# A change to a kernel

A Trainium2 kernel in Tile. Each change is traced through the code before it is run; then its result is given, and at the end why.

## The reference

~~~python
import numpy as np
import jax
import jax.numpy as jnp
def _softmax(x, axis=-1):
    return jax.nn.softmax(x, axis=axis)
def _gelu(x):
    return jax.nn.gelu(x, approximate=True)
def _silu(x):
    return jax.nn.silu(x)
def _sigmoid(x):
    return jax.nn.sigmoid(x)
def _layernorm(x, axis=-1, eps=1e-5):
    m = jnp.mean(x, axis=axis, keepdims=True)
    v = jnp.var(x, axis=axis, keepdims=True)
    return (x - m) / jnp.sqrt(v + eps)
def _scatter_add(tgt, idx, src, axis=0):
    return tgt.at[idx].add(src)
def _segment_sum(src, seg, n):
    return jax.ops.segment_sum(src, seg, n)
kernel_name = 'mk_adj_ffn_d1_adj_256_a23c91'
def setup_inputs(seed: int = 0):
    np.random.seed(seed)
    _w = jnp.asarray
    def _rec_inputs():
        import jax
        import jax.numpy as jnp
        _gk = jax.random.key(seed)
        x = -0.000929 + 1 * jax.random.normal(jax.random.fold_in(_gk, 1), (4096, 256), jnp.float32)
        _w = (1.0 + jnp.arange(4096, dtype=jnp.float32)) ** -0.5
        _w = _w / _w.mean()
        _pij = jnp.clip(0.0078125 * _w[:, None] * _w[None, :], 0.0, 1.0)
        _a = jax.random.uniform(jax.random.fold_in(_gk, 2), (4096, 4096)) < _pij
        adj = _a.astype(jnp.int32)
        return x, adj
    x, adj = _rec_inputs()
    def _L0_gnn_setup():
        import jax, jax.numpy as jnp
        import numpy as np
        N, IN_DIM, OUT_DIM, HEADS = (4096, 256, 256, 4)
        HEAD_DIM = OUT_DIM // HEADS
        NEG_INF = -9000000000000000.0
        LN_EPS = 1e-05
        key = jax.random.key(seed)
        ks = jax.random.split(key, 8)
        x = jax.random.normal(ks[0], (N, IN_DIM), dtype=jnp.float32)
        adj = jax.random.randint(ks[1], (N, N), 0, 2, dtype=jnp.int32)
        W = jax.random.normal(ks[2], (HEADS, IN_DIM, HEAD_DIM), dtype=jnp.float32) * (1.0 / np.sqrt(IN_DIM))
        a1 = jax.random.normal(ks[3], (HEADS, HEAD_DIM), dtype=jnp.float32) * (1.0 / np.sqrt(2 * HEAD_DIM))
        a2 = jax.random.normal(ks[4], (HEADS, HEAD_DIM), dtype=jnp.float32) * (1.0 / np.sqrt(2 * HEAD_DIM))
        Wr = jax.random.normal(ks[5], (IN_DIM, OUT_DIM), dtype=jnp.float32) * (1.0 / np.sqrt(IN_DIM))
        br = jax.random.normal(ks[6], (OUT_DIM,), dtype=jnp.float32) * 0.01
        gamma = jnp.ones((OUT_DIM,), dtype=jnp.float32)
        beta = jnp.zeros((OUT_DIM,), dtype=jnp.float32)
        return {'x': x, 'adj': adj, 'W': W, 'a1': a1, 'a2': a2, 'Wr': Wr, 'br': br, 'gamma': gamma, 'beta': beta}
    _L0_gnn_all = _L0_gnn_setup()
    _L0_gnn_in = {k: v for k, v in _L0_gnn_all.items() if k in ('W', 'a1', 'a2', 'Wr', 'br', 'gamma', 'beta', )}
    del _L0_gnn_all
    def _L0_ffn_setup():
        import jax, jax.numpy as jnp
        import numpy as np
        TOP_K = 2
        key = jax.random.key(seed)
        ks = jax.random.split(key, 4)
        B, L, D, H, E = (8, 4096, 256, 1024, 8)
        s = 0.02
        return {'x': jax.random.normal(ks[0], (B, L, D), jnp.float32), 'Wg': jax.random.normal(ks[1], (D, E), jnp.float32) * s, 'bg': jnp.zeros((E,), jnp.float32), 'W1': jax.random.normal(ks[2], (E, D, H), jnp.float32) * s, 'b1': jnp.zeros((E, H), jnp.float32), 'W2': jax.random.normal(ks[3], (E, H, D), jnp.float32) * s, 'b2': jnp.zeros((E, D), jnp.float32)}
    _L0_ffn_all = _L0_ffn_setup()
    _L0_ffn_in = {k: v for k, v in _L0_ffn_all.items() if k in ('Wg', 'bg', 'W1', 'b1', 'W2', 'b2', )}
    del _L0_ffn_all
    return {
        "x": x,
        "adj": adj,
        "L0_gnn_W": _L0_gnn_in["W"],
        "L0_gnn_a1": _L0_gnn_in["a1"],
        "L0_gnn_a2": _L0_gnn_in["a2"],
        "L0_gnn_Wr": _L0_gnn_in["Wr"],
        "L0_gnn_br": _L0_gnn_in["br"],
        "L0_gnn_gamma": _L0_gnn_in["gamma"],
        "L0_gnn_beta": _L0_gnn_in["beta"],
        "L0_ffn_Wg": _L0_ffn_in["Wg"],
        "L0_ffn_bg": _L0_ffn_in["bg"],
        "L0_ffn_W1": _L0_ffn_in["W1"],
        "L0_ffn_b1": _L0_ffn_in["b1"],
        "L0_ffn_W2": _L0_ffn_in["W2"],
        "L0_ffn_b2": _L0_ffn_in["b2"],
    }
def reference(x, adj, L0_gnn_W, L0_gnn_a1, L0_gnn_a2, L0_gnn_Wr, L0_gnn_br, L0_gnn_gamma, L0_gnn_beta, L0_ffn_Wg, L0_ffn_bg, L0_ffn_W1, L0_ffn_b1, L0_ffn_W2, L0_ffn_b2):
    import jax
    import jax.numpy as jnp
    def _L0_gnn_ref(x, adj, W, a1, a2, Wr, br, gamma, beta):
        import jax, jax.numpy as jnp
        import numpy as np
        N, IN_DIM, OUT_DIM, HEADS = (4096, 256, 256, 4)
        HEAD_DIM = OUT_DIM // HEADS
        NEG_INF = -9000000000000000.0
        LN_EPS = 1e-05
        h = jnp.einsum('nd,hdk->hnk', x, W)
        s_col = jnp.einsum('hnk,hk->hn', h, a1)
        s_row = jnp.einsum('hnk,hk->hn', h, a2)
        e = jax.nn.leaky_relu(s_row[:, :, None] + s_col[:, None, :], negative_slope=0.2)
        e = jnp.where(adj[None, :, :] > 0, e, NEG_INF)
        att = jax.nn.softmax(e, axis=-1)
        h_prime = jnp.einsum('hij,hjk->hik', att, h)
        out = jnp.transpose(h_prime, (1, 0, 2)).reshape(N, OUT_DIM)
        residual = x @ Wr + br
        y = jax.nn.elu(out) + residual
        mu = jnp.mean(y, axis=-1, keepdims=True)
        var = jnp.var(y, axis=-1, keepdims=True)
        return gamma * (y - mu) / jnp.sqrt(var + LN_EPS) + beta
    def _L0_ffn_ref(x, Wg, bg, W1, b1, W2, b2):
        import jax, jax.numpy as jnp
        import numpy as np
        TOP_K = 2
        B, L, D = x.shape
        E = W1.shape[0]
        xf = x.reshape(-1, D)
        gate_logits = xf @ Wg + bg
        top_w, top_i = jax.lax.top_k(gate_logits, TOP_K)
        top_w = jax.nn.softmax(top_w, axis=-1)
        w_dense = jnp.sum(jax.nn.one_hot(top_i, E, dtype=xf.dtype) * top_w[..., None], axis=1)
        out = jnp.zeros_like(xf)
        for e in range(E):
            h = jax.nn.gelu(xf @ W1[e] + b1[e], approximate=False)
            out = out + w_dense[:, e:e + 1] * (h @ W2[e] + b2[e])
        return out.reshape(B, L, D)
    x = x + _L0_gnn_ref(_layernorm(x, axis=-1), adj, L0_gnn_W, L0_gnn_a1, L0_gnn_a2, L0_gnn_Wr, L0_gnn_br, L0_gnn_gamma, L0_gnn_beta)
    x = x + _L0_ffn_ref((_layernorm(x, axis=-1))[None], L0_ffn_Wg, L0_ffn_bg, L0_ffn_W1, L0_ffn_b1, L0_ffn_W2, L0_ffn_b2)[0]
    return x
~~~

## The kernel

This version passes the check below. Parts that the changes do not touch are left out, as marked.

~~~python
from contextlib import ExitStack
from functools import partial
import concourse.bass as bass
import concourse.tile as tile
from concourse import bass_isa, mybir
from concourse._compat import with_exitstack
from concourse.bass import ts
from concourse.masks import make_identity
F32 = mybir.dt.float32
I32 = mybir.dt.int32
BF16 = mybir.dt.bfloat16
AF = mybir.ActivationFunctionType
OP = mybir.AluOpType
AX = mybir.AxisListType
PSUM = bass.MemoryType.PSUM
P = 128
EPS = 1e-5
SLOPE = 0.2
# ... lines 19 to 21 left out
CH = P
TT = 2 * CH
WT = 3 * CH
WARM = 37
LIST = 36 * CH
# ... lines 27 to 49 left out
):
    nc = tc.nc
    N, D = x.shape
    H, _, K = W.shape
    E, _, F = W1.shape
    NT = N // P
    DC = D // P
    FC = F // P
    B = 512
    NB = N // B
    HB = 2
    R = HB * B
    NR = N // R
    EARLY = -(-(2 * (N - R) - E * (TT - 1)) // TT)
# ... lines 64 to 66 left out
    LAG = 6
    W_1, W_2, ID, FIRST, RW = D, D + 1, D + 2, D + 3, D + 4
    TB = B // P
    HK = H * K
    Q = 32
    const = ctx.enter_context(tc.tile_pool(name="const", bufs=1))
    small = ctx.enter_context(tc.tile_pool(name="small", bufs=3))
    ident = const.tile([P, P], F32)
    make_identity(nc, ident)
    made = nc.cur_bb.bb.instructions[-1]
    lists = nc.dram_tensor("lists", [E * LIST, RW], F32, kind="Internal").ap()
    parts = nc.dram_tensor("parts", [NB, H, B], F32, kind="Internal").ap()
    residual = nc.dram_tensor("residual", [N, D], F32, kind="Internal").ap()
# ... lines 80 to 95 left out
    before = const.tile([P, P], BF16)
# ... lines 97 to 104 left out
        nc.vector.tensor_scalar(before, ahead, 0.0, None, op0=OP.is_gt)
# ... lines 106 to 109 left out
    def rstd_of(var, n, part=1.0):
        v = small.tile([P, n], F32, tag="v", name="v")
        nc.vector.tensor_scalar(v, var, part, EPS, op0=OP.mult, op1=OP.add)
# ... lines 113 to 122 left out
    def root_of(var, n, part=1.0, steps=3):
        v = small.tile([P, n], F32, tag="v", name="v")
        nc.vector.tensor_scalar(v, var, part, EPS, op0=OP.mult, op1=OP.add)
# ... lines 126 to 130 left out
        for _ in range(steps):
# ... lines 132 to 135 left out
    def moments(src):
        mv = small.tile([P, TB, 2], F32, tag="mv", name="mv")
# ... lines 138 to 142 left out
    def sums_of(name):
        return small.tile([P, TB], F32, tag=name, name=name)
    def spread(src, total, junk):
        off = sums_of("off")
# ... lines 147 to 154 left out
    moe = ctx.enter_context(tc.tile_pool(name="moe", bufs=1))
    fin = ctx.enter_context(tc.tile_pool(name="fin", bufs=1))
    ps = ctx.enter_context(tc.tile_pool(name="ps", bufs=1, space=PSUM))
    gam = fin.tile([P, D], F32)
    bet = fin.tile([P, D], F32)
    hbar = fin.tile([P, H // 2], F32)
    home = [fin]
    def large(name):
        return home[0].tile([P, TB, D], F32, tag="large", name=name, bufs=3)
    def first_large(name):
        return fin.tile([P, TB, D], F32, tag="first", name=name, bufs=2)
    def loaded(name):
        return fin.tile([P, TB, D], F32, tag="loaded", name=name, bufs=2)
    def residuals(name):
        return fin.tile([P, TB, D], F32, tag="residual", name=name, bufs=1)
    def bank(shape, name):
        return ps.tile(shape, F32, tag="bank", name=name, bufs=3)
    tiny = fin.tile([P, 1], F32)
    nc.vector.memset(tiny, TINY)
    xr0 = moe.tile([CH, 2, RW], F32)
    w10 = moe.tile([P, DC, F], F32)
    b1r = moe.tile([E * FC, P], F32)
# ... lines 177 to 183 stand in the diff
        return plans[0].tile(shape, dtype, name=name, bufs=1)
    def tables(tag, width):
        return {
            "expert": moe_tile(f"expert{tag}", [P, width]),
            "mark": moe_tile(f"mark{tag}", [P, width]),
            "own": moe_tile(f"own{tag}", [P, width, E]),
            "place": moe_tile(f"place{tag}", [P, width]),
            "rows": moe_tile(f"rows{tag}", [P, width]),
# ... lines 192 to 194 left out
            "parts": 3 if tag == "w" else 2,
            "upto": moe_tile(f"upto{tag}", [P, E]),
        }
    def whole(name, n, least):
        more = moe_tile(f"more{name}", [P, E, KT])
        less = moe_tile(f"less{name}", [P, E])
        nc.vector.tensor_scalar(less, n, least, None, op0=OP.subtract)
        nc.vector.tensor_tensor(
            more, less.unsqueeze(2).to_broadcast([P, E, KT]),
# ... lines 204 to 235 left out
            nc.vector.tensor_reduce(t["rows"], past, AX.X, OP.add)
            nc.vector.tensor_tensor(place, place, t["rows"], OP.add)
        nc.vector.tensor_scalar(place, place, float(TT), None, op0=OP.mult)
        nc.vector.tensor_tensor(past, own, n.unsqueeze(1).to_broadcast(wide), OP.mult)
        nc.vector.tensor_reduce(t["rows"], past, AX.X, OP.add)
        nc.vector.tensor_tensor(t["rows"], t["rows"], place, OP.subtract)
# ... lines 242 to 263 left out
    def plan_rest():
# ... lines 265 to 295 left out
            spare = moe_tile(f"spare{name}", [CH, width, t["parts"]])
# ... lines 297 to 315 left out
        for e in range(E):
            end = nc.values_load(
                ends[0:1, e : e + 1], engines=[mybir.EngineType.Pool],
                min_val=e * LIST, max_val=e * LIST + N,
                skip_runtime_bounds_check_because="a list holds each token at most once",
# ... lines 321 to 325 left out
    def after(ins, other, reason):
        tc.add_manual_dep(
            ins, other.name,
# ... lines 329 to 332 left out
    def queue(ins):
        if last[0] is not None:
            tc.add_manual_dep(
                ins.ins, last[0],
                mybir.DependencyInfo(
                    mybir.DependencyClass.NoSync, mybir.DependencyReason.DATA
                ),
# ... lines 340 to 349 stand in the diff
            t["int"][0:1, row, i : i + 1], engines=[mybir.EngineType.SP],
            min_val=0, max_val=top, skip_runtime_bounds_check_because=why,
        )
    def load_rows_of(t, i, xr):
        rows = t["parts"] * CH
        first = entry(t, 1, i, E * LIST - WT)
        ins = nc.sync.dma_start(
            xr, lists[bass.ds(first, rows), :].rearrange("(c p) d -> p c d", p=CH)
        ).ins
        for i in listed:
            after(ins, i, "rows of the tile")
    def load_blocks_of(t, i, xb, known):
        first = entry(t, 1, i, E * LIST - WT)
        rows = lists[bass.ds(first, t["parts"] * CH), :]
        begun = [nc.sync.dma_start(known, rows[:, D:].rearrange("(c p) d -> p c d", p=CH))]
        for c in range(DC):
# ... lines 366 to 370 left out
        for ins in begun:
# ... lines 372 to 376 left out
    with ExitStack() as layer:
        gat = layer.enter_context(tc.tile_pool(name="gat", bufs=1))
        wall = gat.tile([P, DC, HK + 2 * H], F32)
        wr = gat.tile([P, DC, D], F32)
        brm = gat.tile([P, D], F32)
        ab = large("ab").rearrange("p t d -> p (t d)")[:, : 2 * HK]
        ab = ab.rearrange("p (s k) -> p s k", s=2)
        nc.scalar.dma_start(ab[:, 0], over_partitions(a1, HK))
        nc.scalar.dma_start(ab[:, 1], over_partitions(a2, HK))
        for c in range(DC):
            nc.scalar.dma_start(
                wall[:, c, :HK].rearrange("p (h k) -> p h k", h=H),
                W[:, ts(c, P), :].rearrange("h p k -> p h k"),
            )
        nc.scalar.dma_start(wr, Wr.rearrange("(c p) d -> p c d", p=P))
        nc.scalar.dma_start(brm, over_partitions(br, D))
        def rest_of_loads():
            nc.gpsimd.dma_start(wg[:, :, :E], Wg.rearrange("(c p) e -> p c e", p=P))
            nc.gpsimd.dma_start(bgb, over_partitions(bg, E))
            nc.gpsimd.dma_start(gam, over_partitions(gamma, D))
            nc.gpsimd.dma_start(bet, over_partitions(beta, D))
# ... lines 398 to 404 stand in the diff
                pr = large("wa").rearrange("p t d -> p (t d)")[:, : 2 * HK]
                pr = pr.rearrange("p (s k) -> p s k", s=2)
                nc.vector.tensor_tensor(
                    pr, wall[:, c : c + 1, :HK].to_broadcast([P, 2, HK]), ab, OP.mult
                )
                nc.vector.tensor_reduce(
                    wall[:, c, HK:], pr.rearrange("p s (h k) -> p (s h) k", h=H), AX.X, OP.add
                )
            sq = gat.tile([P, DC, H], F32)
            nc.vector.tensor_tensor(sq, wall[:, :, HK : HK + H], wall[:, :, HK : HK + H], OP.mult)
            pl = bank([P, H], "plim")
            for c in range(DC):
# ... lines 417 to 422 stand in the diff
                flag, wide, 0.5 * SPREAD, None, op0=OP.is_gt
            ).ins
        er0 = gat.tile([P, HB, H, B], F32)
        er1 = gat.tile([P, HB, H, B], F32)
        first_masks = er1[:, 0].rearrange("p h r -> p (h r)").bitcast(BF16)
        first_masks = first_masks.rearrange("p (t r) -> p t r", t=TB)
        first_adj = er1[:, 1].rearrange("p h r -> p (h r)").bitcast(I32)
        first_adj = first_adj.rearrange("p (t r) -> p t r", t=2)
        ha = gat.tile([P, NT, HK], F32)
        unit = gat.tile([P, NT, H, HB + 1], F32)
        nc.gpsimd.memset(unit, 0.0)
        sums = gat.tile([P, DC, NB], F32)
        eb = gat.tile([P, NT, H], F32)
        acc = [
            [
                ps.tile([P, B], F32, tag=f"acc{half}{i}", name=f"acc{half}{i}")
                for i in range(H // 2)
            ]
            for half in range(HB)
        ]
        den = ps.tile([P, B], F32, tag="den")
        nc.vector.memset(den, 0.0)
        turned = {}
        def warm_up(n):
            idle = acc[1][1]
            for i in range(n):
                nc.tensor.matmul(
                    idle, all1, all1[:, :1].to_broadcast([P, B]), start=(i == 0), stop=(i == n - 1)
                )
        def rows_loaded(b):
            xb = loaded("xb")
            if b == 0:
                for t in range(TB):
                    nc.sync.dma_start(xb[:, t, :], x[ts(t, P), :])
            else:
                nc.sync.dma_start(xb, rows_of(x, b))
            return xb
        def measured(b, xb=None):
            if xb is None:
# ... lines 462 to 494 stand in the diff
                marks[f"turned{b}"] = nc.scalar.activation(
# ... lines 496 to 502 stand in the diff
            here = slice(b * TB, (b + 1) * TB)
# ... lines 504 to 545 stand in the diff
            if apart:
                nc.scalar.activation(eb[:, here, :], cols, AF.Exp, scale=1.0 - SLOPE)
                nc.vector.tensor_scalar(turn, rows, 0.0, None, op0=OP.max)
                nc.scalar.activation(part, part, AF.Exp, scale=SLOPE - 1.0)
# ... lines 550 to 555 stand in the diff
            cols, rows = sc[:, :, :H], sc[:, :, H:]
            phs = [acc[t // 2][t % 2][:, : HK + 2 * H] for t in range(TB)]
            for t in range(TB):
                for c in range(DC):
                    nc.tensor.matmul(
# ... lines 561 to 570 stand in the diff
            )
            nc.scalar.activation(part, part, AF.Exp, scale=SLOPE - 1.0)
            store_parts(0, part, nc.sync)
            ed = unit[:, :TB, :, 1]
            nc.scalar.activation(ed, cols, AF.Exp, scale=SLOPE)
            nc.scalar.activation(eb[:, :TB, :], cols, AF.Exp, scale=1.0 - SLOPE)
        def factor_first():
            ed = unit[:, :TB, :, 1]
            phs = [acc[t // 2][t % 2][:, : HK + 2 * H] for t in range(TB)]
            for t in range(TB):
                marks["h"] = nc.vector.tensor_tensor(
                    ha[:, t, :].rearrange("p (h k) -> p h k", h=H),
                    phs[t][:, :HK].rearrange("p (h k) -> p h k", h=H),
                    ed[:, t].unsqueeze(2).to_broadcast([P, H, K]), OP.mult,
                ).ins
        def residual_first():
            rb = residuals("rb")
            for t in range(0, TB, 2):
                pr = bank([P, 2, D], "pr")
                for k in range(2):
                    for c in range(DC):
                        nc.tensor.matmul(
                            pr[:, k, :], turned[0][:, c, ts(t + k, P)], wr[:, c, :],
                            start=(c == 0), stop=(c == DC - 1),
                        )
                nc.vector.tensor_tensor(
                    rb[:, t : t + 2, :], pr, brm.unsqueeze(1).to_broadcast([P, 2, D]), OP.add
                )
# ... lines 599 to 605 stand in the diff
                parts[b].rearrange("h (t p) -> h t p", p=P),
                sp,
            )
        def load_rows(er, b, n, queue_of):
            queue_of.dma_start(
                er.rearrange("p s h r -> p (s h r)"), over_partitions(parts[b], n * H * B)
            )
        def mean_of_h():
            xm = small.tile([P, DC], F32, tag="xm", name="xm", bufs=1)
            nc.vector.tensor_reduce(xm, sums, AX.X, OP.add)
            nc.vector.tensor_scalar(xm, xm, 1.0 / N, None, op0=OP.mult)
# ... lines 617 to 626 stand in the diff
            nc.sync.dma_start(
                at,
                adjT[j * P : (j + n) * P, rows.start : rows.stop].rearrange(
                    "(t p) i -> p t i", p=P
                ),
            )
            return at
        def rows_of_head(w, j, half, h):
            for g in range(K // Q):
                here = h % 2 * K + g * Q
                queue(nc.tensor.matmul(
                    acc[half][h // 2][here : here + Q, :],
                    ha[:, j, h * K + g * Q : h * K + (g + 1) * Q], w[half][h],
                    start=(j == 0), stop=(j == NT - 1),
                ))
        def weights_of_head(w, j, half, h):
            here = PLACE[h] * Q
            queue(nc.tensor.matmul(
                den[here : here + HB, :], unit[:, j, h, 1 - half : 1 - half + HB], w[half][h],
# ... lines 646 to 662 stand in the diff
                nc.vector.reciprocal(z[:, :, h : h + 2], pd[:, :, PLACE[h] : PLACE[h] + 2, :HB])
            return z
        def list_rows(xe, y, total, junk):
            off, square = spread(y, total, junk)
            yield
            r = rstd_of(square, TB, 1.0 / D)
            nc.vector.tensor_tensor(off, off, r, OP.mult)
            for t in range(TB):
                nc.scalar.activation(
                    xe[:, t, :D], y[:, t, :], AF.Identity,
                    bias=off[:, t : t + 1], scale=r[:, t : t + 1],
                )
            yield
        def route_rows(b, xe):
            n = xe.shape[1]
            turned_rows = []
            if not ordered[0]:
                yield
            for g in range(0, n, TB):
                xT = large("xT").rearrange("p t d -> p (t d)")
                turned_rows.append(xT.rearrange("p (c i) -> p c i", c=DC))
                for c in range(DC):
                    pt = bank([P, B], "ptx")
# ... lines 686 to 719 left out
            for k in range(2):
# ... lines 721 to 726 left out
                f = small.tile([P, n], F32, tag="first", name="first")
                nc.vector.tensor_reduce(f, o, AX.X, OP.max)
                nc.vector.tensor_tensor(
                    o, o, f.unsqueeze(2).to_broadcast(full), OP.is_equal
# ... lines 731 to 737 left out
            nc.vector.tensor_tensor(d, m[:, 1, :], m[:, 0, :], OP.subtract)
            th = small.tile([P, n], F32, tag="th", name="th")
            nc.scalar.activation(th, d, AF.Tanh, scale=0.5)
# ... lines 741 to 743 left out
            nc.vector.tensor_scalar(xe[:, :, W_2], th, 0.5, 0.5, op0=OP.mult, op1=OP.add)
            nc.vector.scalar_tensor_tensor(
                xe[:, :, ID], p1, 0.0, token[:, b * TB : b * TB + n], op0=OP.mult, op1=OP.add
            )
            yield
# ... lines 749 to 754 stand in the diff
                order_of(nc.tensor.matmul(
                    pk[:, t + 1 :, :], all1,
                    on[:, t : t + 1, :].to_broadcast([P, n - t, E]),
                    start=False, stop=(t == n - 1),
                ))
            if not ordered[0]:
                yield
            rank = small.tile(full, F32, tag="rank", name="rank", bufs=2)
            nc.vector.tensor_tensor(
                rank, pk[:, :n], filled.unsqueeze(1).to_broadcast(full), OP.add
            )
            nc.vector.tensor_tensor(filled, filled, pk[:, n], OP.add)
            nc.vector.tensor_tensor(
                oh, oh, rank.unsqueeze(1).to_broadcast([P, 2, n, E]), OP.mult
# ... lines 769 to 771 left out
            at = small.tile([P, 2, n], I32, tag="at", name="at")
            nc.vector.tensor_copy(at, pos)
            if b == 0:
                missed = small.tile([P, 2, E], F32, tag="missed", name="missed", bufs=1)
                nc.vector.tensor_tensor(
                    missed, rank[:, :2], starts.unsqueeze(1).to_broadcast([P, 2, E]),
                    OP.subtract,
# ... lines 779 to 782 left out
                nc.vector.tensor_tensor(
                    missed, token[:, :2].unsqueeze(2).to_broadcast([P, 2, E]), missed,
                    OP.subtract,
                )
                po = bank([CH, E], "po")
                hit = home[0].tile([P, 2, E, CH], BF16, tag="large", name="hit", bufs=3)
                for t in range(2):
                    nc.vector.tensor_tensor(
                        hit[:, t], across.unsqueeze(1).to_broadcast([P, E, CH]),
                        missed[:, t].unsqueeze(2).to_broadcast([P, E, CH]), OP.is_equal,
                    )
# ... lines 794 to 803 stand in the diff
                for k in range(2):
                    ins = nc.gpsimd.indirect_dma_start(
                        lists, bass.IndirectOffsetOnAxis(ap=at[:, k, t : t + 1], axis=0),
                        xe[:, t, :], None,
                    ).ins
                    for i in listed:
                        tc.declare_no_dep(ins, i.name, reason="other places of the lists")
                    listed.append(ins)
# ... lines 812 to 831 stand in the diff
                    a * HB + half, u[:, half], z[:, :, :, half], xe[:, ts(half, TB)]
                )
            yield from route_rows(a * HB, xe)
        def rows_listed():
            return fin.tile([P, HB * TB, RW], F32, tag="xe", name="xe", bufs=1)
        def finish_block(b, u, z, xe):
            xb = loaded("xf")
            nc.scalar.copy(xb, bet.unsqueeze(1).to_broadcast([P, TB, D]))
            nc.gpsimd.dma_start(xb, rows_of(x, b), accum_op=OP.add)
# ... lines 841 to 854 stand in the diff
                    yield
            m = large("m")
            nc.scalar.activation(m, y, AF.Relu, scale=-1.0)
            nc.scalar.activation(m, m, AF.Exp, scale=-1.0)
            yield
            nc.vector.scalar_tensor_tensor(y, y, 0.0, m, op0=OP.max, op1=OP.add)
            total = sums_of("total")
            for t in range(TB):
                nc.vector.scalar_tensor_tensor(
                    y[:, t, :], y[:, t, :], 0.0, rb[:, t, :], op0=OP.add, op1=OP.add,
                    accum_out=total[:, t : t + 1],
                )
            off, square = spread(y, total, m)
            yield
            r = rstd_of(square, TB, 1.0 / D)
            for t in range(TB):
                nc.vector.scalar_tensor_tensor(
                    y[:, t, :], y[:, t, :], off[:, t : t + 1], gam, op0=OP.add, op1=OP.mult
# ... lines 873 to 882 left out
        def loads_of(b, room):
            xb, rb = loaded("xf"), room("rb")
# ... lines 885 to 887 left out
        def sums_out():
            u = fin.tile([P, HB, H // 2, B], F32, tag="u", name="u", bufs=1)
            ud = fin.tile([P, B], F32, tag="ud", name="ud", bufs=1)
# ... lines 891 to 907 left out
        def last_block(b, u, z, given, xe):
            xb, rb = given
            y = large("y")
            for t in range(0, TB, 2):
                pt = bank([P, 2, HK], "ptr")
# ... lines 913 to 926 left out
            ins = nc.vector.tensor_tensor(y, y, rb, OP.add).ins
# ... lines 928 to 931 left out
            mv = moments(y)
# ... lines 933 to 936 left out
            r, _ = root_of(mv[:, :, 1], TB)
# ... lines 938 to 943 left out
            mv = moments(y)
            r, _ = root_of(mv[:, :, 1], TB)
# ... lines 946 to 960 left out
        def load_mask(a, j):
            at = load_adj(gat, range(a * R, (a + 1) * R), j, 1, 3)
            am = gat.tile([P, R], BF16, tag="am", name="am", bufs=3)
            mask_of(at[:, 0], am)
            return am
        def mask_of(at, am):
            nc.scalar.activation(am, at, AF.Relu, scale=2.0)
# ... lines 968 to 970 left out
        marks = {}
# ... lines 972 to 999 left out
        with tc.If(general > 0) as chosen:
            with tc.tile_pool(name="gen", bufs=2) as work:
# ... lines 1002 to 1008 left out
                for b in range(NB):
                    mine = range(b * B, (b + 1) * B)
                    rows, top = er0[:, 0], er0[:, 1]
                    load_rows(er0[:, :1], b, 1, nc.scalar)
                    nc.vector.memset(top, -BIG)
                    for j in range(NT):
                        if j % 2 == 0:
                            at = load_adj(work, mine, j, 2, 2)
                        off = work.tile([P, B], F32, tag="off", name="off", bufs=1)
# ... lines 1018 to 1028 left out
                    nc.vector.scalar_tensor_tensor(
                        mx, mx, SLOPE, mx, op0=OP.mult, op1=OP.max
                    )
                    for j in range(NT):
                        if j % 2 == 0:
                            at = load_adj(work, mine, j, 2, 2)
                        off = work.tile([P, B], F32, tag="off", name="off", bufs=1)
# ... lines 1036 to 1044 left out
                        nc.vector.scalar_tensor_tensor(
                            w, w, SLOPE, w, op0=OP.mult, op1=OP.max
# ... lines 1047 to 1058 left out
                home[0] = fin
        fresh()
        with chosen.Else():
            with tc.tile_pool(name="sep", bufs=2) as work:
                def weigh(er, am, j, halves):
                    these = slice(halves[0], halves[-1] + 1)
                    mask = am.rearrange("p (s r) -> p s r", s=HB)
                    w = [[] for half in range(HB)]
                    for h in range(H):
                        wh = work.tile([P, HB, B], F32, tag="w", name="w", bufs=10)
                        nc.vector.scalar_tensor_tensor(
                            wh[:, these], er[:, these, h], eb[:, j, h : h + 1], mask[:, these],
                            op0=OP.max, op1=OP.min,
                        )
                        for half in range(HB):
                            w[half].append(wh[:, half])
                    return w
                both = list(range(HB))
# ... lines 1077 to 1105 stand in the diff
                            first_tile()
                        if j == 20 and a + 1 < NR:
                            later = ers[(a + 1) % 2]
                            load_rows(later, (a + 1) * HB, HB, nc.scalar)
                    if a == 0:
                        mean_of_h()
                    er = later
# ... lines 1113 to 1118 stand in the diff
        nch = t["parts"]
        if t is early:
            xr, known = early_rows[i], early_rows[i][:, :, D:]
        else:
            xr = work.tile([P, DC, t["parts"] * CH // Q, Q], F32, tag="xr", name="xr")
            known = work.tile([CH, t["parts"], RW - D], F32, tag="known", name="known")
# ... lines 1125 to 1127 left out
        nc.sync.dma_start(b2b, b2[bass.ds(e, 1)].to_broadcast([CH, D]))
        if t is early and i == 0:
            w1 = w10
        else:
            w1 = work.tile([P, DC, F], F32, tag="w1", name="w1")
            load_first(t, i, w1)
        w2 = work.tile([P, FC, D], F32, tag="w2", name="w2")
        nc.sync.dma_start(w2, W2[bass.ds(e, 1)].rearrange("o (c p) d -> p (o c) d", p=P))
        job = {"t": t, "i": i, "xr": xr, "known": known, "w1": w1, "w2": w2, "nch": nch, "b2b": b2b}
        job["last"] = t is rest and i == SURE - 1
# ... lines 1138 to 1140 left out
    def prepare(job):
# ... lines 1142 to 1147 left out
        bias = work.tile([P, FC], F32, tag="bias", name="bias", bufs=3)
        nc.vector.tensor_reduce(bias, bo, AX.X, OP.add)
        bufs, mine = (1, "_last") if job["last"] else (EARLY + LAG, "")
# ... lines 1151 to 1170 left out
        job.update(bias=bias, ids=ids, share=share)
    def turn(job):
# ... lines 1173 to 1178 left out
        xT = work.tile([P, DC, nch * CH], F32, tag="xT", name="xT")
# ... lines 1180 to 1184 left out
        for c in range(DC):
            pt = bank([P, nch * CH], "pt")
# ... lines 1187 to 1194 left out
    def up(job, xT):
        nch = job["nch"]
        hT = work.tile([P, FC, nch * CH], F32, tag="hT", name="hT")
        for f in range(FC):
            tag = ("acc00", "acc01", "acc10")[turns[0] % 3]
            ph = ps.tile([P, nch * CH], F32, tag=tag, name="ph")
# ... lines 1201 to 1212 left out
    def down(job, hT):
        w2, ids, share, nch, b2b = (job[k] for k in ("w2", "ids", "share", "nch", "b2b"))
        b2s = []
        for k in range(nch):
            bufs, mine = (2, "_last") if job["last"] else (4, "")
# ... lines 1218 to 1251 left out
    ordered[0] = True
    u, ud = sums_out()
# ... lines 1254 to 1259 left out
        for half in range(HB):
# ... lines 1261 to 1282 left out
    xT = turn(job)
    for i in range(len(todo)):
# ... lines 1285 to 1289 left out
        if nxt:
            xT = turn(nxt)
# ... lines 1292 to 1320 left out
def kernel(**inputs):
# ... lines 1322 to 1326 left out
    for name in _INS:
# ... lines 1328 to 1330 left out
        args.append(
            nc.dram_tensor(f"in_{name}", a.shape, mybir.dt.from_np(a.dtype), kind="ExternalInput").ap()
# ... lines 1333 to 1338 left out
~~~

## The check

Each version is built for the chip and then run in the instruction-level simulator with its race detector on. The run must end, and the outputs must be finite and agree with the reference within bounds. A version can fail by a data race, a semaphore race, a deadlock, NaN or inf, wrong values, a read of memory that it has not written, or a refusal by the build. The simulator fills memory that was never written with NaN and refuses most reads of bytes that still belong to an earlier tile. Tile gives a tile its slot at its first write; tiles of one tag take their slots in the order in which the code first writes them, while other ready work may be reordered; a deadlock over slots is found when the kernel is built. The race detector takes semaphore waits and drains, with what follows from them, as order. Queue order serves between TensorE's matmuls and transposes, except in the row-tile case below; on another engine it does not order a compute instruction's write after an earlier compute instruction's read, whatever the distance. It also counts as data races, when nothing orders them, two engines on one PSUM bank and 32-partition quadrant, reads included; two matmuls from different row tiles of one tiling mode into one bank and quadrant; and two Pool instructions in which different Q7 cores both read or both write the same 16 partitions, the cores being counted from each operand's start partition. A wait on an engine's compute instruction covers its earlier compute instructions. Most reads of SBUF or PSUM bytes last written under another tensor's name are refused, padding included.

## Change 1, to the kernel above

~~~diff
--- before.py
+++ after.py
@@ -177,7 +177,7 @@
     bT = moe.tile([P, FC, E], F32)
     def turn_biases():
         pb = bank([P, E * FC], "pb")
-        nc.tensor.transpose(pb, b1r, ident[: E * FC, : E * FC])
+        order_of(nc.tensor.transpose(pb, b1r, ident[: E * FC, : E * FC]))
         nc.vector.tensor_copy(bT, pb.rearrange("p (e f) -> p f e", e=E))
     plans = [moe]
     def moe_tile(name, shape, dtype=F32):
@@ -340,10 +340,11 @@
                 reason="the order of the tiles in TensorE",
             )
         last[0] = ins.ins.name
-    ordered = [False]
+    ordered, strict = [False], [False]
     def order_of(ins):
-        if ordered[0]:
+        if ordered[0] or strict[0]:
             queue(ins)
+        return ins.ins
     why = "the table holds nothing else"
     def entry(t, row, i, top):
         return nc.values_load(
@@ -398,7 +399,8 @@
             nc.gpsimd.dma_start(b1r, b1.rearrange("e (c p) -> (e c) p", p=P))
         all1f = gat.tile([P, P], F32)
         nc.vector.memset(all1f, 1.0)
-        limit = gat.tile([P, H], F32)
+        limits = gat.tile([P, 2 * H], F32)
+        limit = limits[:, H:]
         flag = gat.tile([P, 1], I32)
         def scores_weights():
             for c in range(DC):
@@ -417,6 +419,7 @@
                 nc.tensor.matmul(pl, all1f, sq[:, c, :], start=(c == 0), stop=(c == DC - 1))
             r, v = root_of(pl, H, 1.01 * D, steps=1)
             nc.vector.tensor_tensor(limit, v, r, OP.mult)
+            nc.vector.tensor_scalar(limits[:, :H], limit, -1.0, None, op0=OP.mult)
             wide = gat.tile([P, 1], F32)
             nc.vector.tensor_reduce(wide, limit, AX.X, OP.max)
             marks["flag"] = nc.vector.tensor_scalar(
@@ -462,33 +465,26 @@
                 xb = rows_loaded(b)
             mv = moments(xb)
             r, _ = root_of(mv[:, :, 1], TB)
-            off = None
-            if b < 2:
-                off = sums_of("off")
-                marks["off"] = nc.vector.scalar_tensor_tensor(
-                    off, mv[:, :, 0], -1.0, r, op0=OP.mult, op1=OP.mult
-                ).ins
-            return xb, mv, r, off
-        def norm_block(b, found=None):
-            xb, mv, r, off = found or measured(b)
-            pt = [bank([P, B], f"pt{c}") for c in range(DC)]
-            for t in range(TB):
-                xn = fin.tile([P, D], F32, tag="xn", name="xn", bufs=2)
-                if off is not None:
-                    nc.scalar.activation(
-                        xn, xb[:, t, :], AF.Identity, bias=off[:, t : t + 1],
-                        scale=r[:, t : t + 1],
-                    )
-                else:
-                    nc.vector.tensor_scalar(
-                        xn, xb[:, t, :], mv[:, t, 0:1], r[:, t : t + 1],
-                        op0=OP.subtract, op1=OP.mult,
-                    )
-                for c in range(DC):
-                    ins = nc.tensor.transpose(pt[c][:, ts(t, P)], xn[:, ts(c, P)], ident).ins
-                if b == 0 and t % 2:
-                    with tc.issue_after(ins):
-                        warm_up(5 - t)
+            off = sums_of("off")
+            marks["off"] = nc.vector.scalar_tensor_tensor(
+                off, mv[:, :, 0], -1.0, r, op0=OP.mult, op1=OP.mult
+            ).ins
+            return xb, r, off
+        def normal_row(found, t):
+            xb, r, off = found
+            nc.scalar.activation(
+                xb[:, t, :], xb[:, t, :], AF.Identity, bias=off[:, t : t + 1],
+                scale=r[:, t : t + 1],
+            )
+        def turn_row(pt, xb, t):
+            for c in range(DC):
+                ins = order_of(nc.tensor.transpose(
+                    pt[c][:, ts(t, P)], xb[:, t, ts(c, P)], ident
+                ))
+            return ins
+        def banks_turned():
+            return [bank([P, B], f"pt{c}") for c in range(DC)]
+        def keep_turned(b, pt):
             xT = (first_large if b < 2 else large)("xT")
             xT = xT.rearrange("p t d -> p (t d)").rearrange("p (c i) -> p c i", c=DC)
             for c in range(DC):
@@ -496,7 +492,30 @@
                     xT[:, c, :], pt[c], AF.Copy, accum_out=sums[:, c, b : b + 1]
                 ).ins
             turned[b] = xT
+        def norm_block(b, found=None):
+            found = found or measured(b)
+            pt = banks_turned()
+            for t in range(TB):
+                normal_row(found, t)
+                ins = turn_row(pt, found[0], t)
+                if b == 0 and t % 2:
+                    with tc.issue_after(ins):
+                        warm_up(5 - t)
+            keep_turned(b, pt)
+        def norm_steps(b):
+            found = measured(b)
+            yield
+            for t in range(TB):
+                normal_row(found, t)
+            yield
+            pt = banks_turned()
+            for t in range(TB):
+                turn_row(pt, found[0], t)
+            keep_turned(b, pt)
         def project_block(b, apart):
+            for _ in project_steps(b, apart):
+                pass
+        def project_steps(b, apart):
             xT = turned[b]
             sc = small.tile([P, TB, 2 * H], F32, tag="sc", name="sc")
             rb = residuals("rb")
@@ -504,42 +523,41 @@
             cols, rows = sc[:, :, :H], sc[:, :, H:]
             if not apart:
                 nc.vector.memset(unit[:, here, :, 1], 1.0)
-            for t in range(TB):
-                ph = bank([P, HK + 2 * H], "ph")
-                for c in range(DC):
-                    nc.tensor.matmul(
-                        ph, xT[:, c, ts(t, P)], wall[:, c, :],
-                        start=(c == 0), stop=(c == DC - 1),
-                    )
-                mine = ha[:, b * TB + t, :].rearrange("p (h k) -> p h k", h=H)
-                h4 = ph[:, :HK].rearrange("p (h k) -> p h k", h=H)
-                if apart:
-                    nc.vector.tensor_tensor(
-                        sc[:, t, :H], ph[:, HK : HK + H], limit, OP.subtract
-                    )
-                    nc.vector.tensor_tensor(
-                        sc[:, t, H:], ph[:, HK + H :], limit, OP.add
-                    )
-                    ed = unit[:, b * TB + t, :, 1]
-                    nc.scalar.activation(ed, sc[:, t, :H], AF.Exp, scale=SLOPE)
-                    nc.vector.tensor_tensor(
-                        mine, h4, ed.unsqueeze(2).to_broadcast([P, H, K]), OP.mult
-                    )
-                else:
-                    nc.vector.tensor_copy(sc[:, t, :], ph[:, HK:])
-                    nc.scalar.copy(mine, h4)
-                if t % 2 == 0:
-                    pr = bank([P, 2, D], "pr")
-                for c in range(DC):
-                    nc.tensor.matmul(
-                        pr[:, t % 2, :], xT[:, c, ts(t, P)], wr[:, c, :],
-                        start=(c == 0), stop=(c == DC - 1),
-                    )
-                if t % 2:
-                    nc.vector.tensor_tensor(
-                        rb[:, t - 1 : t + 1, :], pr,
-                        brm.unsqueeze(1).to_broadcast([P, 2, D]), OP.add,
-                    )
+            for t0 in range(0, TB, 2):
+                pair = range(t0, t0 + 2)
+                phs = [bank([P, HK + 2 * H], "ph") for t in pair]
+                for t in pair:
+                    for c in range(DC):
+                        order_of(nc.tensor.matmul(
+                            phs[t - t0], xT[:, c, ts(t, P)], wall[:, c, :],
+                            start=(c == 0), stop=(c == DC - 1),
+                        ))
+                pr = bank([P, 2, D], "pr")
+                for t in pair:
+                    for c in range(DC):
+                        order_of(nc.tensor.matmul(
+                            pr[:, t - t0, :], xT[:, c, ts(t, P)], wr[:, c, :],
+                            start=(c == 0), stop=(c == DC - 1),
+                        ))
+                for t in pair:
+                    ph = phs[t - t0]
+                    mine = ha[:, b * TB + t, :].rearrange("p (h k) -> p h k", h=H)
+                    h4 = ph[:, :HK].rearrange("p (h k) -> p h k", h=H)
+                    if apart:
+                        nc.vector.tensor_tensor(sc[:, t, :], ph[:, HK:], limits, OP.add)
+                        ed = unit[:, b * TB + t, :, 1]
+                        nc.scalar.activation(ed, sc[:, t, :H], AF.Exp, scale=SLOPE)
+                        nc.vector.tensor_tensor(
+                            mine, h4, ed.unsqueeze(2).to_broadcast([P, H, K]), OP.mult
+                        )
+                    else:
+                        nc.vector.tensor_copy(sc[:, t, :], ph[:, HK:])
+                        nc.scalar.copy(mine, h4)
+                nc.vector.tensor_tensor(
+                    rb[:, t0 : t0 + 2, :], pr,
+                    brm.unsqueeze(1).to_broadcast([P, 2, D]), OP.add,
+                )
+                yield
             nc.gpsimd.dma_start(rows_of(residual, b), rb)
             part = small.tile([P, H, TB], F32, tag="part", name="part")
             turn = part.rearrange("p h t -> p t h")
@@ -550,6 +568,8 @@
             else:
                 nc.vector.tensor_copy(eb[:, here, :], cols)
                 nc.vector.tensor_copy(turn, rows)
+            if strict[0]:
+                yield
             store_parts(b, part, nc.scalar if b == 1 else nc.gpsimd)
         def project_first():
             sc = small.tile([P, TB, 2 * H], F32, tag="sc", name="sc")
@@ -561,10 +581,7 @@
                         phs[t], turned[0][:, c, ts(t, P)], wall[:, c, :],
                         start=(c == 0), stop=(c == DC - 1),
                     )
-                nc.vector.tensor_tensor(rows[:, t], phs[t][:, HK + H :], limit, OP.add)
-                nc.vector.tensor_tensor(
-                    cols[:, t], phs[t][:, HK : HK + H], limit, OP.subtract
-                )
+                nc.vector.tensor_tensor(sc[:, t], phs[t][:, HK:], limits, OP.add)
             part = small.tile([P, H, TB], F32, tag="part", name="part")
             nc.vector.tensor_scalar(
                 part.rearrange("p h t -> p t h"), rows, 0.0, None, op0=OP.max
@@ -599,7 +616,7 @@
             nc.gpsimd.dma_start(rows_of(residual, 0), rb)
         def store_parts(b, part, queue_of):
             pp = bank([H * TB, P], "pp")
-            nc.tensor.transpose(pp, part.rearrange("p h t -> p (h t)"), ident)
+            order_of(nc.tensor.transpose(pp, part.rearrange("p h t -> p (h t)"), ident))
             sp = small.tile([H * TB, P], F32, tag="sp", name="sp")
             nc.scalar.copy(sp, pp)
             queue_of.dma_start(
@@ -617,10 +634,10 @@
             pm = bank([P, H // 2], "pm")
             for i in range(H // 2):
                 for c in range(DC):
-                    nc.tensor.matmul(
+                    order_of(nc.tensor.matmul(
                         pm[:, i : i + 1], wall[:, c, ts(i, P)], xm[:, c : c + 1],
                         start=(c == 0), stop=(c == DC - 1),
-                    )
+                    ))
             nc.vector.tensor_scalar(hbar, pm, TINY, None, op0=OP.mult)
         def load_adj(pool, rows, j, n, bufs):
             at = pool.tile([P, n, len(rows)], I32, tag="adj", name="adj", bufs=bufs)
@@ -646,17 +663,22 @@
                 start=(j == 0 and half == 0), stop=(j == NT - 1 and half == HB - 1),
             ))
         def attend(w, j, halves):
-            for half in halves:
-                for h in (1, 0):
-                    rows_of_head(w, j, half, h)
-            for half in halves:
-                for h in (1, 0):
-                    weights_of_head(w, j, half, h)
-                rows_of_head(w, j, half, 2)
-            for half in halves:
-                rows_of_head(w, j, half, 3)
-                for h in (3, 2):
-                    weights_of_head(w, j, half, h)
+            def first_heads():
+                for half in halves:
+                    for h in (1, 0):
+                        rows_of_head(w, j, half, h)
+            def other_heads():
+                for half in halves:
+                    for h in (1, 0):
+                        weights_of_head(w, j, half, h)
+                    rows_of_head(w, j, half, 2)
+                for half in halves:
+                    rows_of_head(w, j, half, 3)
+                    for h in (3, 2):
+                        weights_of_head(w, j, half, h)
+            parts = (first_heads, other_heads)
+            for add in reversed(parts) if j in (0, NT - 1) else parts:
+                add()
         def shares_of(pd):
             z = small.tile([P, TB, H, HB], F32, tag="z", name="z")
             for h in range(0, H, 2):
@@ -749,6 +771,8 @@
             on = small.tile([P, n + 1, E], BF16, tag="on", name="on", bufs=2)
             nc.vector.tensor_tensor(on[:, :n], oh[:, 0], oh[:, 1], OP.add)
             nc.vector.memset(on[:, n], 0.0)
+            if not ordered[0]:
+                yield
             pk = bank([P, n + 1, E], "pk")
             order_of(nc.tensor.matmul(pk, before, on, start=True, stop=False))
             for t in range(n):
@@ -794,10 +818,10 @@
                 yield
                 for e in range(E):
                     for t in range(2):
-                        nc.tensor.matmul(
+                        order_of(nc.tensor.matmul(
                             po[:, e : e + 1], hit[:, t, e, :], token16[:, t : t + 1],
                             start=(t == 0), stop=(t == 1),
-                        )
+                        ))
                 yield
                 nc.vector.tensor_copy(others, po)
             for t in range(n):
@@ -812,20 +836,19 @@
         def finish_blocks(a):
             u = fin.tile([P, HB, H // 2, B], F32, tag="u", name="u", bufs=1)
             ud = fin.tile([P, B], F32, tag="ud", name="ud", bufs=1)
-            for half in range(HB):
-                for i in range(H // 2):
+            nc.scalar.activation(ud, den, AF.Identity, bias=tiny)
+            for i in reversed(range(H // 2)):
+                for half in range(HB):
                     nc.scalar.activation(
                         u[:, half, i], acc[half][i], AF.Identity, bias=hbar[:, i : i + 1]
                     )
-            nc.scalar.activation(ud, den, AF.Identity, bias=tiny)
             yield
             pd = bank([P, TB, H, Q], "pd")
             for t in range(TB):
-                nc.tensor.transpose(
+                order_of(nc.tensor.transpose(
                     pd[:, t].rearrange("p h q -> p (h q)"), ud[:, ts(t, P)], ident
-                )
+                ))
             z = shares_of(pd)
-            yield
             xe = rows_listed()
             for half in range(HB):
                 yield from finish_block(
@@ -841,14 +864,16 @@
             rb = residuals("rb")
             nc.sync.dma_start(rb, rows_of(residual, b))
             y = large("y")
-            for t in range(TB):
-                if t % 2 == 0:
-                    pt = bank([P, 2, HK], "ptr")
+            pts = [bank([P, 2, HK], "ptr") for t in range(0, TB, 2)]
+            for t in range(TB):
                 for i in range(H // 2):
-                    nc.tensor.transpose(pt[:, t % 2, ts(i, P)], u[:, i, ts(t, P)], ident)
+                    order_of(nc.tensor.transpose(
+                        pts[t // 2][:, t % 2, ts(i, P)], u[:, i, ts(t, P)], ident
+                    ))
+            for t in range(TB):
                 for h in range(H):
                     nc.scalar.activation(
-                        y[:, t, ts(h, K)], pt[:, t % 2, ts(h, K)], AF.Copy,
+                        y[:, t, ts(h, K)], pts[t // 2][:, t % 2, ts(h, K)], AF.Copy,
                         scale=z[:, t, h : h + 1],
                     )
                 if t % 2:
@@ -1077,29 +1102,40 @@
                 ers = [er0, er1]
                 er = er0
                 pending = None
+                strict[0] = True
+                norms, steps_of = {}, {}
+                def prepare_at(s):
+                    for b in range(1, NB):
+                        first = {1: 0, 2: TB}.get(b, TB * b)
+                        if b > 1 and first - 3 - 2 * (b > 2) <= s < first - 2 * (b > 2):
+                            if b not in norms:
+                                norms[b] = norm_steps(b)
+                            next(norms[b], None)
+                        if first <= s < first + (3 if b == 1 else 4):
+                            if s == first:
+                                steps_of[b] = project_steps(b, True)
+                            next(steps_of[b], None)
+                            if b == 1 and s == first + 1:
+                                next(steps_of[b])
+                for j in range(TB):
+                    am = first_masks[:, j]
+                    if j > 1:
+                        mask_of(first_adj[:, j - 2], am)
+                    attend(weigh(er, am, j, [0]), j, [0])
+                    prepare_at(j)
+                    if j == 2:
+                        load_rows(er[:, 1:], 1, 1, nc.sync)
+                for j in range(TB):
+                    prepare_at(TB + j)
+                    attend(weigh(er, first_masks[:, j], j, [1]), j, [1])
                 for a in range(NR):
                     later = None
-                    for j in range(NT):
-                        if a == 0 and j % TB == 0 and j // TB + 2 < NB:
-                            norm_block(j // TB + 2)
-                        if a == 0 and j < TB:
-                            am = first_masks[:, j]
-                            if j > 1:
-                                mask_of(first_adj[:, j - 2], am)
-                            attend(weigh(er, am, j, [0]), j, [0])
-                            if j == TB - 1:
-                                project_block(1, True)
-                                load_rows(er[:, 1:], 1, 1, nc.sync)
-                                for i in range(TB):
-                                    attend(weigh(er, first_masks[:, i], i, [1]), i, [1])
-                            continue
-                        if a == 0 and j % TB == 0 and j // TB + 1 < NB:
-                            project_block(j // TB + 1, True)
+                    for j in range(0 if a else TB, NT):
                         attend(weigh(er, load_mask(a, j), j, both), j, both)
+                        if a == 0:
+                            prepare_at(TB + j)
                         if pending and j:
                             next(pending, None)
-                            if j % 2 and a + 1 == NR:
-                                next(pending, None)
                         if a == 1 and j == 1:
                             turn_biases()
                         if a + 1 == NR and j == 29:
@@ -1113,6 +1149,7 @@
                     if a + 1 < NR:
                         pending = finish_blocks(a)
                         next(pending)
+                strict[0] = False
     work = ctx.enter_context(tc.tile_pool(name="ffn", bufs=2))
     early_rows = [xr0]
     def fetch(t, i):
~~~

### Trace

1. Hunks in order.
 - `order_of` around the transpose in `turn_biases`; `order_of` also acts when `strict[0]` is set, and returns `ins.ins`.
 - `limit` becomes the upper half of `limits` [P, 2H]; the lower half gets -limit.
 - `measured` always makes `off` and returns three items. Rows are normalised in place in `xb`, and tag `xn` goes.
 - `norm_steps` and `project_steps` are generators over tag `bank` (3 slots).
 - `project_first` uses one add with `limits`.
 - `store_parts`, `mean_of_h`, `pd`, `pts` and `po` matmuls are queued.
 - `attend` swaps its two parts at j = 0 and NT-1.
 - `route_rows` gains a yield. `finish_blocks` loses one and evacuates `den` first.
 - The main loop is rewritten around `prepare_at`; the doubled `next(pending)` in the last `a` is gone.

2. `limits`. `wall[:, c, HK:]` holds H column scores, then H row scores. The old code did `ph[:, HK : HK + H]` minus limit and `ph[:, HK + H :]` plus limit. `limits[:, :H]` is limit times -1.0 and `limits[:, H:]` is limit, both written in `scores_weights` under the one tile. `sc[:, t, :]` and `ph[:, HK:]` are both [P, 8]. VectorE takes one PSUM tensor input here, which the Trainium skill's PSUM page permits. Values are the same.

3. In-place normalisation. `nc.scalar.activation(xb[:, t, :], xb[:, t, :], ...)` reads and writes identical elements; bias -mean·r and scale r give the old `(x - mean)·r`. Does anyone need raw `xb` later? `moments(xb)` comes earlier in `measured`, and `finish_block` loads x afresh. Lines 972 to 999 are left out, but the diff does not alter them. The transposes read `xb[:, t, ts(c, P)]` after the write, a dependency that Tile tracks.

4. `prepare_at` by hand, with TB = 4, NB = 8. Starts are: b=1 at 0, b=2 at 4, b=3 at 12, b=7 at 28. Norms: b=2 at s = 1, 2, 3; b=3 at 7, 8, 9; b=7 at 23, 24, 25. Each norm has two yields, so its third `next` runs `keep_turned` and sets `turned[b]` before the project starts. A project has two yields in the pair loop and one from `strict[0]`, so the fourth `next` stores the parts. For b=1 the nexts fall at s=0, s=1 twice, s=2; the default-less third one meets the strict yield and does not raise.

5. Are `ha`, `unit` and `eb` written before `attend` reads them? Tiles 4 to 7 are first read at j=4, after s=7; b=1 ended at s=2. Tile 8 is read at j=8, before s=12; b=2 ended at s=7. Tile 12 is read at j=12, before `prepare_at(16)`; b=3 ran s = 12..15, that is j = 8..11. Tile 28: b=7 runs s = 28..31, j = 24..27. Every block is ready just in time.

6. `parts`. Block 1 is stored inside `prepare_at(2)`, then `if j == 2: load_rows(er[:, 1:], 1, 1, nc.sync)` follows in code. The half-1 loop starts afterwards. At j=20 of a=0 `load_rows` wants blocks 2 and 3, stored at s=7 and s=15 (j=11). That load overwrites er1, whose masks were last read in the half-1 loop. The DRAM dependence is stated by code order.

7. PSUM accumulation. In a=0, half 0 runs j = 0..3, then half 1 runs 0..3, then `range(4, NT)` runs both. `rows_of_head` starts each acc quadrant at j=0 of its own half. `den` starts only at j=0, half 0; the half-1 matmuls accumulate [0, ed] columns. With the parts reversed at j=0 for a ≥ 1, each head's `weights_of_head` still does half 0 before half 1 within `other_heads`. Heads sit in different quadrants via `PLACE[h] * Q`, and the Trainium skill's PSUM page makes the start clear per bank and quadrant. No partial sum is cleared. At j = NT-1 the stop flags remain on the last matmul of each.

8. Can the TensorE chain deadlock over the 3 `bank` slots? A project step takes two `ph` and one `pr`, all read before its yield. A norm step takes two `pt`, read by `keep_turned` in the same step. At s=13, b=3's step precedes b=4's third norm step, so its three banks are read earlier in code. No bank survives a yield in a=0. In a=1, j=1: `pd` is read by `shares_of`, two `pts` are then taken, and `pts[1]` stays held over the yield. `turn_biases` needs a fourth tile, whose slot comes from `pd` (or `pts[0]`), already read. `pk` is one held bank over its yield, as is `po`. No later code is needed to free a slot.

9. Other tags. `large` (3): `turned[3]` is written at s=9 and last read at s=13, just before `turned[4]` is written. `loaded` (2): one `xb` is live per norm. `residual` (1): `rb` is sent out at the third project step, before the next block. `off`, `r` and `sc` each have one holder over yields, with three slots. SBUF shrinks by the `xn` slots.

10. Does `pending` finish? Per `a` there are 31 nexts (j = 1..31). The removed yield after `shares_of` and the added one before `pk` cancel, so the count for a=0's generator equals the old one, which had to end in 31 because `pending` was overwritten with no drain. In the last `a` the extra nexts are gone, and `first_tile()` at j=29 needs the lists of a=2. Is it done by then? The `b == 0` branch contains two printed yields which a=2's generator skips. So it ends by the 29th next, at j=29, and `next(pending, None)` stands before the `first_tile()` call. That closes, though with possibly no slack.

11. `finish_blocks` evacuation: `u`, `ud` are written whole before `pd` and `pts` read them; `hbar` comes from `mean_of_h` called before `pending` at a=0, after all `sums` columns (last at s=25). The first `attend` of the next `a` writes `den` first, after the ACT read of it, which Tile orders. `pts[t // 2][:, t % 2]` is fully written before its reads.

12. General branch: `strict` is False, `project_block` drains the generator, and `if strict[0]: yield` is skipped. `issue_after(ins)` receives the instruction, since `order_of` returns `ins.ins`. `strict[0] = False` closes the Else part, and `ordered[0] = True` follows.

13. Weighing: no fault was found. The riskiest access is the read of a=2's lists and counts by `first_tile()`, closed by `next(pending, None)` running before it at j=29 with the count of step 10; next is `bank` under the strict chain, closed by all reads preceding the yields. The remaining uncertainty lies in left-out lines of `route_rows` and `first_tile`. The forecast is that the version passes.

Verdict before the run: it passes the check (chance of passing: 85 in 100).

### Result

The version passed the check.

## Why change 1 passed

A near version produced NaN or inf:

~~~text
NonfiniteError: parts has 262144 nan elements, 100%
~~~

From that version to this one:

~~~diff
--- before.py
+++ after.py
@@ -1104,18 +1104,18 @@
                 pending = None
                 strict[0] = True
-                steps_of = {}
+                norms, steps_of = {}, {}
                 def prepare_at(s):
                     for b in range(1, NB):
-                        at = s - NB // 2 * b
-                        if b > 1 and -5 <= at < -2:
-                            if at == -5:
-                                steps_of[b] = norm_steps(b)
-                            next(steps_of[b], None)
-                        if b == 1:
-                            at += 3
-                        if 0 <= at < 4:
-                            if at == 0:
+                        first = {1: 0, 2: TB}.get(b, TB * b)
+                        if b > 1 and first - 3 - 2 * (b > 2) <= s < first - 2 * (b > 2):
+                            if b not in norms:
+                                norms[b] = norm_steps(b)
+                            next(norms[b], None)
+                        if first <= s < first + (3 if b == 1 else 4):
+                            if s == first:
                                 steps_of[b] = project_steps(b, True)
                             next(steps_of[b], None)
+                            if b == 1 and s == first + 1:
+                                next(steps_of[b])
                 for j in range(TB):
                     am = first_masks[:, j]
@@ -1124,5 +1124,6 @@
                     attend(weigh(er, am, j, [0]), j, [0])
                     prepare_at(j)
-                load_rows(er[:, 1:], 1, 1, nc.sync)
+                    if j == 2:
+                        load_rows(er[:, 1:], 1, 1, nc.sync)
                 for j in range(TB):
                     prepare_at(TB + j)
~~~

The tightest place is the first use of block 1's row factors. `load_rows(er[:, 1:], 1, 1, nc.sync)` reads `parts[1]`, which `store_parts(b, part, ...)` writes only after the last yield of `project_steps`. There are three yields (two in the pair loop, one under `if strict[0]:`), so the fourth `next` issues the store.

In this version `first` is 0 for b = 1. One `next` falls at s=0, two at s=1 (the second from `if b == 1 and s == first + 1:`), and the fourth at s=2. `prepare_at(j)` stands before `if j == 2:` and the load, so the store precedes the read in code and Tile has a write to order it after.

In the near version `at` was s - 4 + 3, so the four calls fell at s = 1, 2, 3, 4. Its load stood after the loop over j = 0..3, so the store came only in `prepare_at(4)`. The read therefore preceded any write of `parts[1]`. The message fits: 128 partitions times H·B = 4·512 is 262144, the size of a one-block broadcast load, all NaN. It names `parts` but not the block; block 1 is the likely one, from the lines that differ. The rule is the check's: memory never written holds NaN.

On a chip. No chip run of this version is shown, and a pass in the simulator leaves that open.

The trace in hindsight. The forecast was right. Steps 4 and 6 decided it: four calls for b = 1 at s=0, s=1 twice and s=2, then "Block 1 is stored inside prepare_at(2)" before the load. Step 13 did not rank this order among its riskiest. Its "closed by all reads preceding the yields" is false for `bank` after a=0: as step 8 says, `pts[1]`, `pk` and `po` are held over a yield and read after it; the slots still sufficed.

Step 5 is false in "Every block is ready just in time": block 1 ends at s=2 and its tiles are first read at j=4. Block 2 ends at s=7, four prepare steps (s = 8..11) before tile 8 is read. The conclusion stands.

Step 10 took the old count of 31 from the passing code, with parts of the generators left out; step 7 took `PLACE` unseen. The pass settles for the simulator the doubt about `first_tile()`; that about the three `bank` slots is settled by the kernel having been built.

To carry over. When straight-line code becomes a generator stepped from a schedule, count the `next` calls up to the one that issues a DRAM store, and check that it comes in code before the load of those bytes.
